# A change to a kernel

A Trainium2 kernel in raw Bass. Each change is traced through the code before it is run; then its result is given, and at the end why.

## The inputs

From the reference program:

~~~python
kernel_name = 'mk_flamingo_gated_d1_seqx_r8_a998d9'
~~~

The reference program's inputs, by name, type and shape:

~~~text
x: float32 [4, 256, 256]
ctx_1024: float32 [4, 256, 128]
g_xattn: float32 [1]
g_ffn: float32 [1]
L0_xattn_in_proj_w: float32 [256, 128]
L0_xattn_conv_w: float32 [256, 4]
L0_xattn_conv_b: float32 [256]
L0_xattn_x_proj_w: float32 [40, 256]
L0_xattn_dt_proj_w: float32 [256, 8]
L0_xattn_dt_proj_b: float32 [256]
L0_xattn_A_log: float32 [256, 16]
L0_xattn_D: float32 [256]
L0_ffn_gate_w: float32 [256, 8]
L0_ffn_w0: float32 [8, 256, 512]
L0_ffn_w1: float32 [8, 256, 512]
L0_ffn_wo: float32 [8, 512, 256]
L0_ffn_decoder_segment_ids: int32 [4, 256]
L0_ffn_decoder_positions: int32 [4, 256]
~~~

## The kernel

This version passes the check below. Parts that the changes do not touch are left out, as marked.

~~~python
from contextlib import ExitStack
import numpy as np
import concourse.bass as bass
from concourse import mybir
F32 = mybir.dt.float32
F32R = mybir.dt.float32r
I32 = mybir.dt.int32
U32 = mybir.dt.uint32
ALU = mybir.AluOpType
ACT = mybir.ActivationFunctionType
AX_X = mybir.AxisListType.X
P = 128
B, L, DX = 4, 256, 256
DM, DI, DS, DC, DR = 128, 256, 16, 4, 8
E, MH, TOPK = 8, 512, 2
TOK = B * L
NBLK = TOK // P
NQ = 2
QB = B // NQ
QT = QB * L
QBLK = QT // P
CH = P // DS
GRP = 64
NG = DI // GRP
TPG = GRP // CH
TPH = 2 * TPG
SLOTS = (TOK * TOPK - E) // P + E
EPS = 1e-5
PE_POST = (34, 44, 48, 51)
GATE_AT = (20, 36, 52)
RESIDUAL_AT = (38, 40)
VARIANCE_AT = 41
RSTD_AT = 43
BEST_AT = 53
PLACE_AT = 57
ROOT_AT = 42
NORM_AT = (44, 46)
XNT_AT = (48, 50)
LEAD = 4
ACT_UPPER = [(2, 1, 0), (2, 1, 1), (4, 1, 2), (4, 1, 3)] + [(4 * c + 4 + m // 2 * 2, c, m) for c in (2, 3) for m in range(4)]
POOL_LOWER = [(4, (1, 0)), (8, (1, 1)), (12, (2, 0)), (16, (2, 1)), (20, (3, 0))]
DVE_SPLIT = [(4, 1, 2), (6, 1, 3), (10, 2, None), (14, 3, None), (18, 2, 2), (18, 2, 3),
             (22, 3, 1), (22, 3, 2), (24, 3, 3)]
UNROLL = 6
DVE_EARLY = 3
DVE_MIDDLE = 5
WARM = (5, 1, 4, 3)
POOL_BLOCKS = (1, 3, 5)
DVE_BLOCKS = tuple(i for i in range(NBLK) if i not in POOL_BLOCKS)
DVE_W0 = 7
COLS = SLOTS + SLOTS % 2
AHEAD = 2
RING = 4
def build(nc, x, ctx_1024, g_xattn, g_ffn, in_proj_w, conv_w, conv_b, x_proj_w, dt_proj_w, dt_proj_b,
          A_log, D, gate_w, w0, w1, wo, out):
    stack = ExitStack()
    with stack:
        def sb(name, shape, dt=F32):
            return stack.enter_context(nc.sbuf_tensor(name, shape, dt))
        def sem(name):
            return stack.enter_context(nc.semaphore(name))
# ... lines 62 to 64 left out
        WO = sb("WO", [P, E, 4, DX])
        early = WO[:, :, :, :].rearrange("p e k n -> p (e k n)")
        taken = [0]
        def early_part(n):
            taken[0] += n
            return early[:, taken[0] - n:taken[0]]
# ... lines 71 to 75 left out
        flat = lambda t: t.rearrange("p a b -> p (a b)")
# ... lines 77 to 102 left out
        ones = sb("ones", [P, P])
        before = sb("before", [P, P])
# ... lines 105 to 134 left out
        result_id = sb("result_id", [P, NQ, TOPK, QBLK])
        iota_row = sb("iota_row", [P, P])
        spare_id = sb("spare_id", [P, 1])
        hot = sb("hot", [P, NQ, TOPK, QBLK, E])
        mask = sb("mask", [P, NQ, QBLK, E])
        rank = sb("rank", [P, NQ, QBLK, E])
        carry = sb("carry", [P, E, QBLK])
        blocksum = sb("blocksum", [P, NQ, E, QBLK])
        upto = sb("upto", [P, NQ, E, QBLK])
        count = sb("count", [P, NQ, E])
        iota_k = sb("iota_k", [P, E, NBLK])
        over = sb("over", [P, E, NBLK])
        tiles = sb("tiles", [P, E])
        tile_end = sb("tile_end", [P, E])
        first_slot = sb("first_slot", [P, E])
        iota_s = sb("iota_s", [P, SLOTS, E])
        iota_c = sb("iota_c", [P, 1, COLS])
        slot_f = sb("slot_f", [P, SLOTS])
        slot_tab = sb("slot_tab", [P, SLOTS], I32)
        picked = sb("picked", [P, NQ, TOPK, QBLK, E])
        rank_f = sb("rank_f", [P, NQ, TOPK, QBLK])
        rank_i = sb("rank_i", [P, NQ, TOPK, QBLK], I32)
        row_i = sb("row_i", [P, NQ, TOPK, QBLK], I32)
        row_f = sb("row_f", [P, NQ, TOPK, QBLK])
        tile_i = sb("tile_i", [P, NQ, TOPK, QBLK], I32)
        slot_of = sb("slot_of", [P, NQ * TOPK * QBLK])
        spare = sb("spare", [P, COLS])
        y_at = sb("y_at", [P, COLS], U32)
        x_at = sb("x_at", [P, COLS], U32)
        gap = sb("gap", [P, NBLK])
        egap = sb("egap", [P, NBLK])
        eden = sb("eden", [P, NBLK])
        wts = sb("wts", [P, TOPK, NBLK])
# ... lines 168 to 171 left out
        def overlay(name, shape, offset):
            return nc.alloc_sbuf_tensor_at(name, shape, F32R, offset=offset)
        x_tile = [spread_f[:, i * DX:(i + 1) * DX] for i in range(2)]
        row_hot = overlay("row_hot", [P, NQ * TOPK * QBLK, P], at_states)
        slot_id = overlay("slot_id", [P, NQ * TOPK * QBLK, COLS], at_hC + 2 * DX * 4)
# ... lines 177 to 186 left out
        PD = [stack.enter_context(nc.psum_tensor(f"PD{i}", [P, 512], F32)) for i in range(2)]
        PU = [stack.enter_context(nc.psum_tensor(f"PU{i}", [P, 512], F32)) for i in range(2)]
        PY = stack.enter_context(nc.psum_tensor("PY", [P, 2, QT], F32))
        PZ = [stack.enter_context(nc.psum_tensor(f"PZ{i}", [P, 512], F32)) for i in range(2)]
# ... lines 191 to 196 left out
        CONV = [bank[i] for i in (0, 1)]
        XI = [bank[i] for i in (2, 4)]
        DT = [bank[i][0:DR, :] for i in (5, 1)]
        BC = [[bank[6], bank[0]], [bank[5], bank[6]]]
        DRAW = [bank[i] for i in (3, 7, 2, 4)]
        x_rows = nc.dram_tensor("x_rows", [TOK, DX], F32, kind="Internal").ap()
        y_rows = nc.dram_tensor("y_rows", [TOPK * TOK + P, DX], F32, kind="Internal").ap()
# ... lines 204 to 220 left out
        x_stored, row_hot_ok, slot_id_ok, table_ps, y_at_ok, x_at_ok = map(
            sem, ("x_stored", "row_hot_ok", "slot_id_ok", "table_ps", "y_at_ok", "x_at_ok"))
        x2_ok, stats2_ok, std2_ok, rstd2_ok, xn_ok, xnT_ps, xnT_ok, logit_ps, logit_ok = map(
            sem, ("x2_ok", "stats2_ok", "std2_ok", "rstd2_ok", "xn_ok", "xnT_ps", "xnT_ok", "logit_ps", "logit_ok"))
        route, mask_ok, rank_ps, rank_out, egap_ok, slots_ok = map(
            sem, ("route", "mask_ok", "rank_ps", "rank_out", "egap_ok", "slots_ok"))
# ... lines 227 to 240 left out
        def part_of(c, m):
            k = m % 2
            return (d_parts, du_parts)[m // 2][:, 2 * c + k, :], (delta, du)[m // 2][c], k
        def upper(eng, copy, c, m):
            parts, src, k = part_of(c, m)
            rows = slice(GRP * k, GRP * (k + 1))
            eng.wait_ge((delta_ok, du_ok)[m // 2][c], 1)
            copy(parts[rows, :], src[rows, :]).then_inc(hi_ok[c], 1)
        def lower(eng, c, m, done):
            parts, src, k = part_of(c, m)
            rows, other = slice(GRP * k, GRP * (k + 1)), slice(GRP * (1 - k), GRP * (2 - k))
            eng.wait_ge(hi_ok[c], m + 1)
            eng.tensor_tensor(parts[other, :], src[rows, :], parts[rows, :], ALU.subtract).then_inc(done, 1)
        def split(eng, W, lo, hi, hi_ok, done, experts):
            for e in experts:
                eng.wait_ge(hi_ok, e + 1)
                eng.tensor_tensor(lo[:, e, :, :].rearrange("p k m -> p (k m)"), W[:, e, :, :].rearrange("p k m -> p (k m)"),
                                  hi[:, e, :, :].rearrange("p k m -> p (k m)"), ALU.subtract).then_inc(done, 1)
        def split_W0(eng, experts):
            split(eng, W0, W0_lo, W0_hi, W0_hi_ok, W0_split, experts)
        def split_W1(eng, experts):
            split(eng, W1, W1_lo, W1_hi, W1_hi_ok, W1_split, experts)
        def rows_hot(eng, q):
            n = TOPK * QBLK
            rf = row_f[:, q, :, :].rearrange("p k t -> p (k t)").rearrange("p (n o) -> p n o", o=1).to_broadcast((P, n, P))
            ri = iota_row[:, :].rearrange("p (o r) -> p o r", o=1).to_broadcast((P, n, P))
            eng.wait_ge(row_f_ok, q + 1)
            eng.tensor_tensor(row_hot[:, q * n:(q + 1) * n, :], ri, rf, ALU.is_equal).then_inc(row_hot_ok, 1)
        def delta_and_du(eng, c):
            eng.wait_ge(sp_ln_ok, c + 1)
            eng.wait_ge(base_ok, c + 1)
            eng.tensor_tensor(delta[c], sp_ln[c], sp_rest[c], ALU.add).then_inc(delta_ok[c], 1)
            eng.wait_ge(delta_ok[c], 1)
            eng.tensor_tensor(du[c], delta[c], u[:, c // 2, c % 2, :], ALU.mult).then_inc(du_ok[c], 1)
        @block.sync
        def _(sp):
# ... lines 277 to 351 left out
            def times_C(q, at, end):
                pool.wait_ge(bc_ok[q], 2)
                with pool.Fori(0, (end - at) // RING) as t:
                    for i in range(RING):
                        n = RING * t + (at + i)
                        pool.wait_ge(scan_done, n + 1 + AHEAD)
                        pool.wait_ge(y_done, n + 1)
                        pool.tensor_tensor(hC[:, i % 2, :], states[:, i, :], C_rep[:, q, :],
                                           ALU.mult).then_inc(hc_done, 1)
# ... lines 361 to 373 left out
            def x_gather(s):
                if s >= 2:
                    pool.wait_ge(xT_ps, s - 1)
                pool.indirect_dma_start(out=x_tile[s % 2], out_offset=None, in_=x_rows,
                                        in_offset=bass.IndirectOffsetOnAxis(ap=x_at[:, s:s + 1], axis=0)).then_inc(x_in[s % 2], 16)
# ... lines 379 to 416 left out
            def exp_table():
                act.activation(scratch[:, :], tg[0:1, 0:1], ACT.Exp).then_inc(table_ok, 1)
            def normed(b):
                act.wait_ge(rstd2_ok, 2)
                for i in range(2 * b, 2 * b + 2):
                    act.activation(xn[:, i, :], xs[:, i, :], ACT.Identity, bias=nmr[:, i:i + 1],
                                   scale=rstd[:, 1, i:i + 1]).then_inc(xn_ok, 1)
            def xnT_out(k):
                act.wait_ge(xnT_ps, k + 1)
                act.activation(xnT[:, k, :], PZ[k][:, :], ACT.Copy).then_inc(xnT_ok, 1)
            def upper_W(W, hi, e, done):
                act.activation(hi[:, e, :, :].rearrange("p k m -> p (k m)"), W[:, e, :, :].rearrange("p k m -> p (k m)"),
                               ACT.Copy).then_inc(done, 1)
            def silu_u(c):
                q, h = divmod(c, 2)
                if q:
                    act.wait_ge(taps_ok[h], DC)
                else:
                    act.wait_ge(conv_ps, c + 1)
                act.activation(u[:, q, h, :], u[:, q, h, :] if q else CONV[c], ACT.Silu, bias=cols[:, 0, h:h + 1]).then_inc(u_ok, 1)
            def silu_z(i):
                act.activation(zs[:, i, :], xs[:, i, :], ACT.Silu, bias=nmr[:, i:i + 1],
                               scale=rstd[:, 0, i:i + 1]).then_inc(zs_ok, 1)
# ... lines 440 to 467 left out
            def decay(at, end):
                with act.Fori(at // 2, end // 2) as t:
                    for i in range(2):
                        n = 2 * t + i
                        act.wait_ge(d_spread, n + 1)
                        act.wait_ge(scan_done, n + 1)
                        act.activation(dA[:, i, :].rearrange("p (b l) -> p b l", b=QB)[:, :, 1:L],
                                       PD[i][:, :].rearrange("p (b l) -> p b l", b=QB)[:, :, 1:L],
                                       ACT.Exp, scale=Aneg[:, bass.ds(n, 1)]).then_inc(exp_done, 1)
            def root(q):
                act.wait_ge(stats2_ok, (q + 1) * (2 * QBLK + 1))
                act.activation(std[:, 1, q * QBLK:(q + 1) * QBLK], vare[:, 1, q * QBLK:(q + 1) * QBLK], ACT.Sqrt).then_inc(std2_ok, 1)
# ... lines 480 to 519 left out
            def xT_out(s, i):
                act.wait_ge(xT_ps, s + 1)
                if not (isinstance(s, int) and s < 2):
                    act.wait_ge(u_ps, s - 1)
                act.activation(xT_hi[i].rearrange("p k t -> p (k t)"), bank[6][:, i * DX:(i + 1) * DX], ACT.Copy).then_inc(xT_ok, 1)
            def silu(s, i):
                act.wait_ge(g_ps, s + 1)
                if not (isinstance(s, int) and s < 2):
                    act.wait_ge(hidT_ps, s - 1)
                act.activation(hid[:, i, :], bank[i][:, :], ACT.Silu).then_inc(silu_ok, 1)
            def hidT_out(s, i):
                act.wait_ge(hidT_ps, s + 1)
                if not (isinstance(s, int) and s < 1):
                    act.wait_ge(y_ps, s)
                act.activation(hidT_hi[:, :, :].rearrange("p k t -> p (k t)"), bank[4 + i], ACT.Copy).then_inc(hidT_ok, 1)
            def WO_out(s):
                expert = act.value_load(slot_tab[0:1, bass.ds(s, 1)], min_val=0, max_val=E - 1)
                if not (isinstance(s, int) and s < 1):
                    act.wait_ge(y_ps, s)
                for h in range(2):
                    cut = slice(2 * h, 2 * h + 2)
                    act.activation(WO_hi[:, cut, :].rearrange("p k n -> p (k n)"),
                                   WO[:, bass.ds(expert, 1), cut, :].rearrange("p o k n -> p (o k n)"), ACT.Copy).then_inc(WO_ok, 1)
            def y_out_of_bank(s, i, reused):
                act.wait_ge(y_ps, s + 1)
                if reused is not None:
                    act.wait_ge(y_out[i], reused)
                act.activation(y_tile[i], bank[7][:, i * DX:(i + 1) * DX], ACT.Copy).then_inc(y_sb, 1)
            def expert_tile(s, i, reused):
                hidT_out(s, i)
                if not (isinstance(s, int) and s + 2 >= SLOTS):
                    xT_out(s + 2, i)
                if not (isinstance(s, int) and s < 1):
                    y_out_of_bank(s - 1, 1 - i, reused)
                if not (isinstance(s, int) and s + 1 >= SLOTS):
                    silu(s + 1, 1 - i)
                    WO_out(s + 1)
# ... lines 557 to 575 left out
        def _(pe):
# ... lines 577 to 606 left out
            def of_u(w, dest, q, done):
                for h in range(2):
                    mm = pe.matmul(dest, w[h], u[:, q, h, :], start=(h == 0), stop=(h == 1))
                mm.then_inc(done, 1)
            w_dt = [xprojT_dt[:, h, :] for h in range(2)]
            w_B, w_C = ([w[:, h, :, :].rearrange("p c n -> p (c n)") for h in range(2)] for w in (xprojT_B, xprojT_C))
            def delta_raw(q):
                pe.wait_ge(dt_ok, q + 1)
                for h in range(2):
                    pe.matmul(DRAW[2 * q + h], dtwT[:, h, :], dt_lo[:, q, :], start=True, stop=True).then_inc(draw_ps, 1)
# ... lines 617 to 629 left out
            def spread_tile(g, j, n):
                pe.wait_ge(exp_done, n + 1)
                pe.matmul(PD[j % 2][:, :], spread[:, j, :], d_parts[:, bass.ds(g, 1), :].rearrange("p o t -> p (o t)"),
                          start=True, stop=True).then_inc(d_spread, 1)
                pe.wait_ge(dbu_done, n + 1)
                pe.matmul(PU[j % 2][:, :], spread[:, j, :], du_parts[:, bass.ds(g, 1), :].rearrange("p o t -> p (o t)"),
                          start=True, stop=True).then_inc(du_spread, 1)
            def sum_states(h, j, n):
                pe.wait_ge(hc_done, n + 1 + RING)
                pe.matmul(PY[:, bass.ds(h, 1), :].rearrange("p o t -> p (o t)"), sum16[:, j, :], hC[:, j % 2, :],
                          start=(j == 0), stop=(j == TPH - 1)).then_inc(y_done, 1)
            def half(q, it, last=False, hooks={}):
                if q:
                    pe.wait_ge(gz_ok, it - 1)
                for j in range(TPH):
                    n = it * TPH + j
                    if j + LEAD < TPH or not last:
                        spread_tile(it * 2 + (j + LEAD) // TPG, (j + LEAD) % TPG, n + LEAD)
                    sum_states(it - 2 * q, j, n)
                    if j in hooks:
                        hooks[j]()
            def turn_gz(q):
                pe.wait_ge(gz_ok, 2 * q + 2)
                if q:
                    pe.wait_ge(rank_out, 1)
                for r in range(QB):
                    for l in range(2):
                        for h in range(2):
                            mm = pe.transpose(PZ[r][:, l * DX + h * P:l * DX + (h + 1) * P],
                                              zs[:, q * QBLK + 2 * r + h, l * P:(l + 1) * P], ident[:, :])
                    mm.then_inc(turned_ps, 1)
            def turn_xn(q):
                pe.wait_ge(xn1_ok if q else xn_ok, QBLK)
                for k in range(2):
                    for r in range(QBLK):
                        mm = pe.transpose(PZ[k][:, r * P:(r + 1) * P], xn[:, q * QBLK + r, k * P:(k + 1) * P], ident[:, :])
                    mm.then_inc(xnT_ps, 1)
            def router(q):
                pe.wait_ge(xnT1_ok if q else xnT_ok, 2)
                for r in range(QBLK):
                    for k in range(2):
                        mm = pe.matmul(PZ[1][:, r * E:(r + 1) * E], xnT[:, k, r * P:(r + 1) * P], gate_sb[:, k, :],
                                       start=(k == 0), stop=(k == 1))
                mm.then_inc(logit_ps, 1)
            def ranks(q):
                pe.wait_ge(mask_ok, q + 1)
                m = mask[:, q, :, :].rearrange("p t e -> p (t e)")
                pe.matmul(PZ[0][:, 0:QBLK * E], before[:, :], m, start=True, stop=True)
                pe.matmul(PZ[0][:, 64:64 + QBLK * E], ones[:, :], m, start=True, stop=True).then_inc(rank_ps, 1)
            pe.wait_ge(spread_ok, 1)
            pe.wait_ge(abs_ok, 4)
# ... lines 681 to 684 left out
            def parts_of(c):
                pe.wait_ge(hi_ok[c], 4)
                pe.wait_ge(pool_lo, 2 + sum(part[0] <= c for _, part in POOL_LOWER))
                pe.wait_ge(dve_lo[c], 2 if c == 0 else sum(part == c and m is not None for _, part, m in DVE_SPLIT))
            parts_of(0)
            for j in range(LEAD):
# ... lines 691 to 697 left out
            def keep_warm(n):
                for _ in range(n):
                    pe.matmul(PD[0][:, :], ident[:, :], WO[:, 0, 0:2, :].rearrange("p k n -> p (k n)"), start=True, stop=True)
            pe.wait_ge(ld["w"], 16 * 3 * E)
            pe.wait_ge(exp_done, NQ * 2 * TPH + AHEAD)
            turn_gz(1)
            keep_warm(WARM[0])
            turn_xn(1)
            router(1)
            keep_warm(WARM[1])
            ranks(1)
            keep_warm(WARM[2])
            pe.wait_ge(row_hot_ok, NQ)
            pe.wait_ge(slot_id_ok, 1)
            n = NQ * TOPK * QBLK
            for j in range(n):
                mm = pe.matmul(PZ[1][:, 0:COLS], row_hot[:, j, :], slot_id[:, j, :], start=(j == 0), stop=(j == n - 1))
            mm.then_inc(table_ps, 1)
            keep_warm(WARM[3])
            pe.wait_ge(slots_ok, 1)
            pe.wait_ge(ld["w"], 16 * 3 * E)
            def x_turn(s, i, loaded):
                pe.wait_ge(x_in[i], loaded)
                if not (isinstance(s, int) and s < 1):
                    pe.wait_ge(xT_split, s)
                for k in range(2):
                    mm = pe.transpose(bank[6][:, i * DX + k * P:i * DX + (k + 1) * P], x_tile[i][:, k * P:(k + 1) * P], ident[:, :])
                mm.then_inc(xT_ps, 1)
            def product(hi, lo, dest, i, expert, done):
                terms = [(x, w, k) for x, w in ((xT_hi, hi), (xT_hi, lo), (xT_lo, hi)) for k in range(2)]
                for n, (x, w, k) in enumerate(terms):
                    mm = pe.matmul(dest[i][:, :], x[i][:, k, :], w[:, bass.ds(expert, 1), k, :].rearrange("p o m -> p (o m)"),
                                   start=(n == 0), stop=(n == len(terms) - 1))
                mm.then_inc(done, 1)
            def gate(s, i, expert):
                pe.wait_ge(xT_split, s + 1)
                if not (isinstance(s, int) and s < 2):
                    pe.wait_ge(silu_ok, s - 1)
                product(W0_hi, W0_lo, bank[0:2], i, expert, g_ps)
            def up(s, i, expert):
                if not (isinstance(s, int) and s < 2):
                    pe.wait_ge(hid_ok, s - 1)
                product(W1_hi, W1_lo, bank[2:4], i, expert, u_ps)
            def hid_turn(s, i):
                pe.wait_ge(hid_ok, s + 1)
                if not (isinstance(s, int) and s < 2):
                    pe.wait_ge(hidT_split, s - 1)
                for k in range(4):
                    mm = pe.transpose(bank[4 + i][:, k * P:(k + 1) * P], hid[:, i, k * P:(k + 1) * P], ident[:, :])
                mm.then_inc(hidT_ps, 1)
# ... lines 748 to 761 left out
            def expert_of(s):
                return pe.value_load(slot_tab[0:1, bass.ds(s, 1)], min_val=0, max_val=E - 1)
            def step(s, i, loaded, turn=True, nxt=True):
                if nxt:
                    follows = expert_of(s + 1)
                if turn:
                    x_turn(s + 2, i, loaded)
                hid_turn(s, i)
                if nxt:
                    gate(s + 1, 1 - i, follows)
                    up(s + 1, 1 - i, follows)
                down(s, i)
# ... lines 774 to 789 left out
        def _(dve):
# ... lines 791 to 793 left out
            for h in range(2):
                for k in range(DC):
                    dve.tensor_scalar(tapw[:, h, k, :], inw[:, h, :], convw[:, h, k:k + 1], None, ALU.mult).then_inc(tapw_ok, 1)
            for q in range(NQ):
                dve.wait_ge(ctxT_ps, 4 * (q + 1))
# ... lines 799 to 805 left out
            dve.wait_ge(stats_ok, 2 * NBLK)
            dve.tensor_scalar(vare[:, 0, :], mv[:, 0, :, 1], EPS, None, ALU.add).then_inc(stats_ok, 1)
            def tap(h, back):
                q_u = u[:, 1, h, :].rearrange("p (b l) -> p b l", b=QB)
                xi = XI[h].rearrange("p (b l) -> p b l", b=QB)
                w = convw[:, h, DC - 1 - back:DC - back]
                if back == 0:
                    dve.wait_ge(xi_ps, h + 1)
                    dve.tensor_scalar(q_u, xi, w, None, ALU.mult).then_inc(taps_ok[h], 1)
                else:
                    dve.wait_ge(taps_ok[h], back)
                    dve.scalar_tensor_tensor(out=q_u[:, :, back:], in0=xi[:, :, 0:L - back], scalar=w, in1=q_u[:, :, back:],
                                             op0=ALU.mult, op1=ALU.add).then_inc(taps_ok[h], 1)
            tap(0, 0)
            tap(1, 0)
# ... lines 821 to 823 left out
            dve.scalar_tensor_tensor(out=nmr[:, :], in0=mv[:, 0, :, 0], scalar=-1.0, in1=rstd[:, 0, :],
                                     op0=ALU.mult, op1=ALU.mult).then_inc(rstd_ok, 1)
            dve.wait_ge(smallT_ps, 1)
            dve.tensor_copy(cols[:, :, :].rearrange("p v h -> p (v h)"), cols_ps).then_inc(cols_ok, 1)
# ... lines 828 to 839 left out
            def dt_out(q):
                dve.wait_ge(dt_ps, q + 1)
                dve.tensor_copy(dt_lo[:, q, :], DT[q]).then_inc(dt_ok, 1)
            def bc_out(n):
                dve.wait_ge(bc_ps, n + 1)
                dve.tensor_copy((B_rep, C_rep)[n][:, 0, :], BC[0][n]).then_inc(bc_ok[0], 1)
            def relu(c):
                dve.wait_ge(draw_ps, c + 1)
                dve.tensor_scalar(sp_relu[c], DRAW[c], cols[:, 1, c % 2:c % 2 + 1], 0.0, ALU.add, ALU.max).then_inc(relu_ok, 1)
            def rounding(q):
                for c in (2 * q, 2 * q + 1):
                    dve.wait_ge(sp_exp_ok, c + 1)
                    dve.tensor_scalar(sp_rest[c], sp_exp[c], 1.0, None, ALU.add).then_inc(one_plus, 1)
                for c in (2 * q, 2 * q + 1):
                    dve.wait_ge(one_plus, c + 1)
                    dve.scalar_tensor_tensor(out=sp_rest[c], in0=sp_rest[c], scalar=1.0, in1=sp_exp[c],
                                             op0=ALU.subtract, op1=ALU.subtract).then_inc(rest_ok, 1)
            dt_out(0)
            dt_out(1)
# ... lines 859 to 861 left out
            for k in range(NQ):
                dve.tensor_scalar(Aneg[:, k * NG * TPG:(k + 1) * NG * TPG], Aexp[:, :], -1.0, None, ALU.mult).then_inc(Aneg_ok, 1)
            relu(2)
            relu(3)
# ... lines 866 to 878 left out
            def drive(q, j, n):
                dve.wait_ge(du_spread, n + 1)
                dve.wait_ge(hc_done, n + 1)
                dve.tensor_tensor(states[:, j, :], PU[j % 2][:, :], B_rep[:, q, :], ALU.mult).then_inc(dbu_done, 1)
            def scan(j, n):
                dve.wait_ge(exp_done, n + 1 + AHEAD)
                dve.wait_ge(dbu_done, n + 1 + AHEAD)
                dve.tensor_tensor_scan(states[:, j, :], dA[:, j % 2, :], states[:, j, :], 0.0,
                                       ALU.mult, ALU.add).then_inc(scan_done, 1)
            def drive_and_scan(q, j, n):
                if q < NQ:
                    drive(q, (j + 1) % RING, n + 1)
                scan(j, n)
            def tiles_to(q, at, end):
                last = (q + 1) * 2 * TPH - 1
                turns = (min(end, last) - at) // RING
                if turns:
                    with dve.Fori(0, turns) as t:
                        for i in range(RING):
                            drive_and_scan(q, (at + i) % RING, RING * t + (at + i))
                for n in range(at + RING * turns, end):
                    drive_and_scan(q + (n == last), n % RING, n)
                return end
            def run(q, at, *work):
                for after, do in work:
                    at = tiles_to(q, at, after)
                    do()
                tiles_to(q, at, (q + 1) * 2 * TPH)
            def gated(q, h, it):
                dve.wait_ge(y_done, AHEAD + (it + 1) * TPH)
                if it:
                    dve.wait_ge(gz_ok, it)
                yb = PY[:, bass.ds(h, 1), :].rearrange("p o t -> p (o t)")
                uh = u[:, q, bass.ds(h, 1), :].rearrange("p o t -> p (o t)")
                dve.scalar_tensor_tensor(out=skip[:, :], in0=uh, scalar=cols[:, 2, bass.ds(h, 1)], in1=yb,
                                         op0=ALU.mult, op1=ALU.add).then_inc(skip_ok, 1)
                dve.wait_ge(skip_ok, it + 1)
                zh = zs[:, :, :].rearrange("p (r h) l -> p h r l", h=2)[:, bass.ds(h, 1), 2 * q:2 * q + 2, :].rearrange("p o r l -> p (o r) l")
                dve.tensor_tensor(zh, skip[:, :].rearrange("p (r l) -> p r l", r=QB), zh, ALU.mult).then_inc(gz_ok, 1)
            def residual(q, r):
                b = q * QB + r
                dve.wait_ge(turned_ps, b + 1)
                xb = xs[:, 2 * b:2 * b + 2, :].rearrange("p t d -> p (t d)")
                dve.scalar_tensor_tensor(out=xb, in0=PZ[r][:, :], scalar=tg[:, 0:1], in1=xb,
                                         op0=ALU.mult, op1=ALU.add).then_inc(x2_ok, 1)
                dve.wait_ge(x2_ok, b + 1)
                for i in range(2 * b, 2 * b + 2):
                    dve.bn_stats(stats[:, 1, i, :], xs[:, i, :]).then_inc(stats2_ok, 1)
            def variance(q):
                base = q * (2 * QBLK + 1)
                cut = slice(q * QBLK, (q + 1) * QBLK)
                dve.wait_ge(stats2_ok, base + QBLK)
                for i in range(q * QBLK, (q + 1) * QBLK):
                    dve.bn_aggr(mv[:, 1, i, :], stats[:, 1, i, :]).then_inc(stats2_ok, 1)
                dve.wait_ge(stats2_ok, base + 2 * QBLK)
                dve.tensor_scalar(vare[:, 1, cut], mv[:, 1, cut, 1], EPS, None, ALU.add).then_inc(stats2_ok, 1)
            def normed(q):
                cut = slice(q * QBLK, (q + 1) * QBLK)
                dve.wait_ge(std2_ok, q + 1)
                dve.reciprocal(rstd[:, 1, cut], std[:, 1, cut]).then_inc(rstd2_ok, 1)
                dve.wait_ge(rstd2_ok, 2 * q + 1)
                dve.scalar_tensor_tensor(out=nmr[:, cut], in0=mv[:, 1, cut, 0], scalar=-1.0, in1=rstd[:, 1, cut],
                                         op0=ALU.mult, op1=ALU.mult).then_inc(rstd2_ok, 1)
            steps = [0]
            def link(ins):
                ins.then_inc(route, 1)
                steps[0] += 1
                dve.wait_ge(route, steps[0])
            def best_two(q):
                cut = slice(q * QBLK, (q + 1) * QBLK)
                dve.wait_ge(logit_ps, q + 1)
                link(dve.tensor_copy(logits[:, cut, :].rearrange("p t e -> p (t e)"), PZ[1][:, 0:QBLK * E]))
                for r in range(QBLK):
                    ins = dve.max(top[:, q * QBLK + r, :], logits[:, q * QBLK + r, :])
                    if r < QBLK - 1:
                        ins.then_inc(route, 1)
                        steps[0] += 1
                link(ins)
                for r in range(QBLK):
                    ins = dve.max_index(topi[:, q * QBLK + r, :], top[:, q * QBLK + r, :], logits[:, q * QBLK + r, :])
                    if r < QBLK - 1:
                        ins.then_inc(route, 1)
                        steps[0] += 1
                link(ins)
                link(dve.tensor_copy(topf[:, cut, :], topi[:, cut, 0:TOPK]))
                for k in range(TOPK):
                    ins = dve.tensor_tensor(hot[:, q, k, :, :], iota_e[:, :, :], topf[:, cut, k:k + 1].to_broadcast((P, QBLK, E)), ALU.is_equal)
                    if k == 0:
                        ins.then_inc(route, 1)
                        steps[0] += 1
                link(ins)
                dve.tensor_tensor(mask[:, q, :, :], hot[:, q, 0, :, :], hot[:, q, 1, :, :], ALU.add).then_inc(mask_ok, 1)
            def places(q):
                dve.wait_ge(rank_ps, q + 1)
                dve.wait_ge(consts, 20)
                sums = blocksum[:, q, :, :]
                dve.tensor_copy(rank[:, q, :, :].rearrange("p t e -> p (t e)"), PZ[0][:, 0:QBLK * E]).then_inc(rank_out, 1)
                dve.wait_ge(rank_out, 2 * q + 1)
                dve.tensor_copy(sums, PZ[0][:, 64:64 + QBLK * E].rearrange("p (t e) -> p e t", e=E)).then_inc(rank_out, 1)
                dve.wait_ge(rank_out, 2 * q + 2)
                link(dve.tensor_tensor_scan(upto[:, q, :, :].rearrange("p e t -> p (e t)"), carry[:, :, :].rearrange("p e t -> p (e t)"),
                                            sums.rearrange("p e t -> p (e t)"), 0.0, ALU.mult, ALU.add))
                if q == 0:
                    link(dve.tensor_copy(count[:, 0, :], upto[:, 0, :, QBLK - 1]))
                else:
                    link(dve.tensor_tensor(count[:, 1, :], upto[:, 1, :, QBLK - 1], count[:, 0, :], ALU.add))
                link(dve.tensor_tensor(upto[:, q, :, :], upto[:, q, :, :], sums, ALU.subtract))
                link(dve.tensor_tensor(rank[:, q, :, :], rank[:, q, :, :], upto[:, q, :, :].rearrange("p e t -> p t e"), ALU.add))
                if q:
                    link(dve.tensor_tensor(rank[:, q, :, :], rank[:, q, :, :],
                                           count[:, 0, :].rearrange("p (o e) -> p o e", o=1).to_broadcast((P, QBLK, E)), ALU.add))
                for k in range(TOPK):
                    ins = dve.tensor_tensor(picked[:, q, k, :, :], hot[:, q, k, :, :], rank[:, q, :, :], ALU.mult)
                    if k == 0:
                        ins.then_inc(route, 1)
                        steps[0] += 1
                link(ins)
                flat_q = lambda t: t[:, q, :, :].rearrange("p k t -> p (k t)")
                link(dve.tensor_reduce(flat_q(rank_f), picked[:, q, :, :, :].rearrange("p k t e -> p (k t) e"), AX_X, ALU.add))
                link(dve.tensor_copy(rank_i[:, q, :, :], rank_f[:, q, :, :]))
                link(dve.tensor_scalar(row_i[:, q, :, :], rank_i[:, q, :, :], P - 1, None, ALU.bitwise_and))
                dve.tensor_copy(row_f[:, q, :, :], row_i[:, q, :, :]).then_inc(row_f_ok, 1)
            dve.sem_inc(dbu_done, AHEAD)
            drive(0, 0, 0)
            split_c = [(after, lambda c=c, m=m: delta_and_du(dve, c) if m is None else lower(dve, c, m, dve_lo[c]))
                       for after, c, m in DVE_SPLIT]
            run(0, 0, *sorted([*split_c, (GATE_AT[0], lambda: gated(0, 0, 0))], key=lambda w: w[0]))
            run(1, 2 * TPH, (GATE_AT[1], lambda: gated(0, 1, 1)), (RESIDUAL_AT[0], lambda: residual(0, 0)),
                (RESIDUAL_AT[1], lambda: residual(0, 1)), (VARIANCE_AT, lambda: variance(0)), (RSTD_AT, lambda: normed(0)),
                (GATE_AT[2], lambda: gated(1, 0, 2)),
                (BEST_AT, lambda: best_two(0)), (PLACE_AT, lambda: places(0)))
            gated(1, 1, 3)
            residual(1, 0)
            residual(1, 1)
            variance(1)
            normed(1)
            for i in range(QBLK, NBLK):
                dve.tensor_scalar(xn[:, i, :], xs[:, i, :], mv[:, 1, i, 0:1], rstd[:, 1, i:i + 1],
                                  ALU.subtract, ALU.mult).then_inc(xn1_ok, 1)
            dve.wait_ge(xnT_ps, 2 * NQ - 1)
            dve.tensor_copy(xnT[:, 0, :], PZ[0][:, :]).then_inc(xnT1_ok, 1)
            split_W0(dve, range(DVE_EARLY))
            best_two(1)
            rows_hot(dve, 0)
            places(1)
            rows_hot(dve, 1)
            cnt = count[:, 1, :].rearrange("p (e o) -> p e o", o=1).to_broadcast((P, E, NBLK))
            link(dve.tensor_tensor(over[:, :, :], cnt, iota_k[:, :, :], ALU.is_gt))
            link(dve.tensor_reduce(tiles[:, :], over[:, :, :], AX_X, ALU.add))
            link(dve.tensor_tensor_scan(tile_end[:, :], ones[:, 0:E], tiles[:, :], 0.0, ALU.mult, ALU.add))
            link(dve.tensor_tensor(first_slot[:, :], tile_end[:, :], tiles[:, :], ALU.subtract))
            n = NQ * TOPK * QBLK
            hot_n = hot[:, :, :, :, :].rearrange("p q k t e -> p (q k t) e")
            picked_n = picked[:, :, :, :, :].rearrange("p q k t e -> p (q k t) e")
            of_n = lambda t: t[:, :, :, :].rearrange("p q k t -> p (q k t)")
            link(dve.tensor_tensor(picked_n, hot_n, first_slot[:, :].rearrange("p (o e) -> p o e", o=1).to_broadcast((P, n, E)), ALU.mult))
            link(dve.tensor_reduce(slot_of[:, :], picked_n, AX_X, ALU.add))
            link(dve.tensor_scalar(of_n(tile_i), of_n(rank_i), P.bit_length() - 1, None, ALU.logical_shift_right))
            link(dve.tensor_copy(of_n(rank_f), of_n(tile_i)))
            link(dve.tensor_tensor(slot_of[:, :], slot_of[:, :], of_n(rank_f), ALU.add))
            wide = lambda t: t.rearrange("p (n o) -> p n o", o=1).to_broadcast((P, n, COLS))
            link(dve.tensor_tensor(slot_id[:, :, :], iota_c[:, :, :].to_broadcast((P, n, COLS)), wide(slot_of[:, :]), ALU.is_equal))
            dve.tensor_tensor(slot_id[:, :, :], slot_id[:, :, :], wide(of_n(result_id)), ALU.mult).then_inc(slot_id_ok, 1)
            dve.tensor_tensor(gap[:, :], top[:, :, 1], top[:, :, 0], ALU.subtract).then_inc(gap_ok, 1)
            link(dve.tensor_tensor(ended[:, :, :], iota_s[:, :, :],
                                   tile_end[:, :].rearrange("p (o e) -> p o e", o=1).to_broadcast((P, SLOTS, E)), ALU.is_ge))
            link(dve.tensor_reduce(slot_f[:, :], ended[:, :, :], AX_X, ALU.add))
            link(dve.tensor_scalar(slot_f[:, :], slot_f[:, :], float(E - 1), None, ALU.min))
            dve.tensor_copy(slot_tab[:, :], slot_f[:, :]).then_inc(slots_ok, 1)
            split_W0(dve, range(DVE_EARLY, DVE_MIDDLE))
            dve.wait_ge(table_ps, 1)
            link(dve.tensor_scalar(spare[:, :], PZ[1][:, 0:COLS], 0.0, spare_id[:, 0:1], ALU.is_equal, ALU.mult))
            dve.scalar_tensor_tensor(out=y_at[:, :], in0=PZ[1][:, 0:COLS], scalar=-1.0, in1=spare[:, :],
                                     op0=ALU.add, op1=ALU.add).then_inc(y_at_ok, 1)
            dve.wait_ge(y_at_ok, 1)
            dve.tensor_scalar(x_at[:, :], y_at[:, :], TOK - 1, None, ALU.bitwise_and).then_inc(x_at_ok, 1)
            dve.wait_ge(egap_ok, 1)
            link(dve.tensor_scalar(eden[:, :], egap[:, :], 1.0, None, ALU.add))
            link(dve.reciprocal(eden[:, :], eden[:, :]))
            link(dve.tensor_scalar(wts[:, 0, :], eden[:, :], tg[:, 1:2], None, ALU.mult))
            dve.tensor_tensor(wts[:, 1, :], wts[:, 0, :], egap[:, :], ALU.mult).then_inc(wts_ok, 1)
            split_W0(dve, range(DVE_MIDDLE, DVE_W0))
            def split_x(s, i):
                dve.wait_ge(xT_ok, s + 1)
                dve.tensor_tensor(xT_lo[i].rearrange("p k t -> p (k t)"), bank[6][:, i * DX:(i + 1) * DX],
                                  xT_hi[i].rearrange("p k t -> p (k t)"), ALU.subtract).then_inc(xT_split, 1)
            def hidden(s, i):
                dve.wait_ge(silu_ok, s + 1)
                dve.wait_ge(u_ps, s + 1)
                dve.tensor_tensor(hid[:, i, :], bank[2 + i][:, :], hid[:, i, :], ALU.mult).then_inc(hid_ok, 1)
            def split_hidT(s, i):
                dve.wait_ge(hidT_ok, s + 1)
                dve.tensor_tensor(hidT_lo[:, :, :].rearrange("p k t -> p (k t)"), bank[4 + i],
                                  hidT_hi[:, :, :].rearrange("p k t -> p (k t)"), ALU.subtract).then_inc(hidT_split, 1)
            def split_WO(s):
                expert = dve.value_load(slot_tab[0:1, bass.ds(s, 1)], min_val=0, max_val=E - 1)
                for h in range(2):
                    cut = slice(2 * h, 2 * h + 2)
                    dve.wait_ge(WO_ok, 2 * s + h + 1)
                    dve.tensor_tensor(WO_lo[:, cut, :].rearrange("p k n -> p (k n)"),
                                      WO[:, bass.ds(expert, 1), cut, :].rearrange("p o k n -> p (o k n)"),
                                      WO_hi[:, cut, :].rearrange("p k n -> p (k n)"), ALU.subtract).then_inc(WO_split, 1)
            split_x(0, 0)
            split_x(1, 1)
# ... lines 1083 to 1098 left out
            for n, i in enumerate(DVE_BLOCKS):
                dve.wait_ge(fetched[i // 2], 16 * TOPK)
                for k in range(TOPK):
                    if k:
                        dve.wait_ge(comb[0], n + 1)
                    dve.scalar_tensor_tensor(out=xs[:, i, :], in0=got[k][:, i, :], scalar=wts[:, k, i:i + 1],
                                             in1=xs[:, i, :], op0=ALU.mult, op1=ALU.add).then_inc(comb[k], 1)
INPUTS = ("x", "ctx_1024", "g_xattn", "g_ffn", "L0_xattn_in_proj_w", "L0_xattn_conv_w", "L0_xattn_conv_b",
          "L0_xattn_x_proj_w", "L0_xattn_dt_proj_w", "L0_xattn_dt_proj_b", "L0_xattn_A_log", "L0_xattn_D",
          "L0_ffn_gate_w", "L0_ffn_w0", "L0_ffn_w1", "L0_ffn_wo")
def kernel(**inputs):
# ... lines 1110 to 1113 left out
    for name in INPUTS:
        a = np.ascontiguousarray(inputs[name])
        arrays["in_" + name] = a
        args.append(nc.dram_tensor("in_" + name, a.shape, mybir.dt.from_np(a.dtype), kind="ExternalInput").ap())
    out = nc.dram_tensor("out", (B, L, DX), F32, kind="ExternalOutput").ap()
# ... lines 1119 to 1122 left out
~~~

## The check

Each version is built for the chip and then run in the instruction-level simulator with its race detector on. The run must end, and the outputs must be finite and agree with the reference within bounds. A version can fail by a data race, a semaphore race, a deadlock, NaN or inf, wrong values, a read of memory that it has not written, or a refusal by the build. The simulator fills memory that was never written with NaN and refuses most reads of bytes that still belong to an earlier tile.

## Change 1, to the kernel above

~~~diff
--- before.py
+++ after.py
@@ -152,6 +152,7 @@
         slot_f = sb("slot_f", [P, SLOTS])
         slot_tab = sb("slot_tab", [P, SLOTS], I32)
         picked = sb("picked", [P, NQ, TOPK, QBLK, E])
+        first_of = sb("first_of", [P, NQ * TOPK * QBLK, E])
         rank_f = sb("rank_f", [P, NQ, TOPK, QBLK])
         rank_i = sb("rank_i", [P, NQ, TOPK, QBLK], I32)
         row_i = sb("row_i", [P, NQ, TOPK, QBLK], I32)
@@ -651,7 +652,7 @@
             def turn_gz(q):
                 pe.wait_ge(gz_ok, 2 * q + 2)
                 if q:
-                    pe.wait_ge(rank_out, 1)
+                    pe.wait_ge(rank_out, 2)
                 for r in range(QB):
                     for l in range(2):
                         for h in range(2):
@@ -707,10 +708,11 @@
             keep_warm(WARM[1])
             ranks(1)
             keep_warm(WARM[2])
-            pe.wait_ge(row_hot_ok, NQ)
             pe.wait_ge(slot_id_ok, 1)
             n = NQ * TOPK * QBLK
             for j in range(n):
+                if j % (n // NQ) == 0:
+                    pe.wait_ge(row_hot_ok, j // (n // NQ) + 1)
                 mm = pe.matmul(PZ[1][:, 0:COLS], row_hot[:, j, :], slot_id[:, j, :], start=(j == 0), stop=(j == n - 1))
             mm.then_inc(table_ps, 1)
             keep_warm(WARM[3])
@@ -968,36 +970,77 @@
                         steps[0] += 1
                 link(ins)
                 dve.tensor_tensor(mask[:, q, :, :], hot[:, q, 0, :, :], hot[:, q, 1, :, :], ALU.add).then_inc(mask_ok, 1)
+            def mark(ins):
+                ins.then_inc(route, 1)
+                steps[0] += 1
+                return steps[0]
+            def need(step):
+                dve.wait_ge(route, step)
             def places(q):
+                last = q == NQ - 1
                 dve.wait_ge(rank_ps, q + 1)
                 dve.wait_ge(consts, 20)
-                sums = blocksum[:, q, :, :]
-                dve.tensor_copy(rank[:, q, :, :].rearrange("p t e -> p (t e)"), PZ[0][:, 0:QBLK * E]).then_inc(rank_out, 1)
+                sums, rk, hot_q = blocksum[:, q, :, :], rank[:, q, :, :], picked[:, q, :, :, :]
+                earlier = count[:, 0, :].rearrange("p (o e) -> p o e", o=1).to_broadcast((P, QBLK, E))
+                n = NQ * TOPK * QBLK
+                of_n = lambda t: t[:, :, :, :].rearrange("p q k t -> p (q k t)")
+                dve.tensor_copy(sums, PZ[0][:, 64:64 + QBLK * E].rearrange("p (t e) -> p e t", e=E)).then_inc(rank_out, 1)
+                in_bank = PZ[0][:, 0:QBLK * E].rearrange("p (t e) -> p t e", e=E)
+                if last:
+                    dve.tensor_tensor(rk, in_bank, earlier, ALU.add).then_inc(rank_out, 1)
+                else:
+                    dve.tensor_copy(rk, in_bank).then_inc(rank_out, 1)
                 dve.wait_ge(rank_out, 2 * q + 1)
-                dve.tensor_copy(sums, PZ[0][:, 64:64 + QBLK * E].rearrange("p (t e) -> p e t", e=E)).then_inc(rank_out, 1)
+                up = mark(dve.tensor_tensor_scan(upto[:, q, :, :].rearrange("p e t -> p (e t)"), carry[:, :, :].rearrange("p e t -> p (e t)"),
+                                                 sums.rearrange("p e t -> p (e t)"), 0.0, ALU.mult, ALU.add))
+                need(up)
+                if last:
+                    counted = mark(dve.tensor_tensor(count[:, 1, :], upto[:, q, :, QBLK - 1], count[:, 0, :], ALU.add))
+                else:
+                    counted = mark(dve.tensor_copy(count[:, 0, :], upto[:, q, :, QBLK - 1]))
+                before_block = mark(dve.tensor_tensor(sums, upto[:, q, :, :], sums, ALU.subtract))
+                if last:
+                    need(counted)
+                    cnt = count[:, 1, :].rearrange("p (e o) -> p e o", o=1).to_broadcast((P, E, NBLK))
+                    exceeded = mark(dve.tensor_tensor(over[:, :, :], cnt, iota_k[:, :, :], ALU.is_gt))
+                need(before_block)
                 dve.wait_ge(rank_out, 2 * q + 2)
-                link(dve.tensor_tensor_scan(upto[:, q, :, :].rearrange("p e t -> p (e t)"), carry[:, :, :].rearrange("p e t -> p (e t)"),
-                                            sums.rearrange("p e t -> p (e t)"), 0.0, ALU.mult, ALU.add))
-                if q == 0:
-                    link(dve.tensor_copy(count[:, 0, :], upto[:, 0, :, QBLK - 1]))
-                else:
-                    link(dve.tensor_tensor(count[:, 1, :], upto[:, 1, :, QBLK - 1], count[:, 0, :], ALU.add))
-                link(dve.tensor_tensor(upto[:, q, :, :], upto[:, q, :, :], sums, ALU.subtract))
-                link(dve.tensor_tensor(rank[:, q, :, :], rank[:, q, :, :], upto[:, q, :, :].rearrange("p e t -> p t e"), ALU.add))
-                if q:
-                    link(dve.tensor_tensor(rank[:, q, :, :], rank[:, q, :, :],
-                                           count[:, 0, :].rearrange("p (o e) -> p o e", o=1).to_broadcast((P, QBLK, E)), ALU.add))
+                ranked = mark(dve.tensor_tensor(rk, rk, sums.rearrange("p e t -> p t e"), ALU.add))
+                if last:
+                    need(exceeded)
+                    tiled = mark(dve.tensor_reduce(tiles[:, :], over[:, :, :], AX_X, ALU.add))
+                need(ranked)
                 for k in range(TOPK):
-                    ins = dve.tensor_tensor(picked[:, q, k, :, :], hot[:, q, k, :, :], rank[:, q, :, :], ALU.mult)
-                    if k == 0:
-                        ins.then_inc(route, 1)
-                        steps[0] += 1
-                link(ins)
-                flat_q = lambda t: t[:, q, :, :].rearrange("p k t -> p (k t)")
-                link(dve.tensor_reduce(flat_q(rank_f), picked[:, q, :, :, :].rearrange("p k t e -> p (k t) e"), AX_X, ALU.add))
-                link(dve.tensor_copy(rank_i[:, q, :, :], rank_f[:, q, :, :]))
-                link(dve.tensor_scalar(row_i[:, q, :, :], rank_i[:, q, :, :], P - 1, None, ALU.bitwise_and))
+                    chosen = mark(dve.tensor_tensor(picked[:, q, k, :, :], hot[:, q, k, :, :], rk, ALU.mult))
+                if last:
+                    need(tiled)
+                    ends = mark(dve.tensor_tensor_scan(tile_end[:, :], ones[:, 0:E], tiles[:, :], 0.0, ALU.mult, ALU.add))
+                need(chosen)
+                flat = lambda t: t[:, q, :, :].rearrange("p k t -> p (k t)")
+                summed = mark(dve.tensor_reduce(flat(rank_f), hot_q.rearrange("p k t e -> p (k t) e"), AX_X, ALU.add))
+                if last:
+                    need(ends)
+                    starts = mark(dve.tensor_tensor(first_slot[:, :], tile_end[:, :], tiles[:, :], ALU.subtract))
+                need(summed)
+                whole = mark(dve.tensor_copy(rank_i[:, q, :, :], rank_f[:, q, :, :]))
+                if last:
+                    need(starts)
+                    hot_n = hot[:, :, :, :, :].rearrange("p q k t e -> p (q k t) e")
+                    first = mark(dve.tensor_tensor(first_of[:, :, :], hot_n, first_slot[:, :].rearrange("p (o e) -> p o e", o=1).to_broadcast((P, n, E)), ALU.mult))
+                need(whole)
+                in_tile = mark(dve.tensor_scalar(row_i[:, q, :, :], rank_i[:, q, :, :], P - 1, None, ALU.bitwise_and))
+                before_it = mark(dve.tensor_scalar(tile_i[:, q, :, :], rank_i[:, q, :, :], P.bit_length() - 1, None, ALU.logical_shift_right))
+                if last:
+                    slots = mark(dve.tensor_reduce(slot_of[:, :], first_of[:, :, :], AX_X, ALU.add))
+                need(before_it)
+                before_it = mark(dve.tensor_copy(rank_f[:, q, :, :], tile_i[:, q, :, :]))
                 dve.tensor_copy(row_f[:, q, :, :], row_i[:, q, :, :]).then_inc(row_f_ok, 1)
+                if last:
+                    need(max(slots, before_it))
+                    link(dve.tensor_tensor(slot_of[:, :], slot_of[:, :], of_n(rank_f), ALU.add))
+                    wide = lambda t: t.rearrange("p (n o) -> p n o", o=1).to_broadcast((P, n, COLS))
+                    link(dve.tensor_tensor(slot_id[:, :, :], iota_c[:, :, :].to_broadcast((P, n, COLS)), wide(slot_of[:, :]), ALU.is_equal))
+                    dve.tensor_tensor(slot_id[:, :, :], slot_id[:, :, :], wide(of_n(result_id)), ALU.mult).then_inc(slot_id_ok, 1)
             dve.sem_inc(dbu_done, AHEAD)
             drive(0, 0, 0)
             split_c = [(after, lambda c=c, m=m: delta_and_du(dve, c) if m is None else lower(dve, c, m, dve_lo[c]))
@@ -1022,23 +1065,6 @@
             rows_hot(dve, 0)
             places(1)
             rows_hot(dve, 1)
-            cnt = count[:, 1, :].rearrange("p (e o) -> p e o", o=1).to_broadcast((P, E, NBLK))
-            link(dve.tensor_tensor(over[:, :, :], cnt, iota_k[:, :, :], ALU.is_gt))
-            link(dve.tensor_reduce(tiles[:, :], over[:, :, :], AX_X, ALU.add))
-            link(dve.tensor_tensor_scan(tile_end[:, :], ones[:, 0:E], tiles[:, :], 0.0, ALU.mult, ALU.add))
-            link(dve.tensor_tensor(first_slot[:, :], tile_end[:, :], tiles[:, :], ALU.subtract))
-            n = NQ * TOPK * QBLK
-            hot_n = hot[:, :, :, :, :].rearrange("p q k t e -> p (q k t) e")
-            picked_n = picked[:, :, :, :, :].rearrange("p q k t e -> p (q k t) e")
-            of_n = lambda t: t[:, :, :, :].rearrange("p q k t -> p (q k t)")
-            link(dve.tensor_tensor(picked_n, hot_n, first_slot[:, :].rearrange("p (o e) -> p o e", o=1).to_broadcast((P, n, E)), ALU.mult))
-            link(dve.tensor_reduce(slot_of[:, :], picked_n, AX_X, ALU.add))
-            link(dve.tensor_scalar(of_n(tile_i), of_n(rank_i), P.bit_length() - 1, None, ALU.logical_shift_right))
-            link(dve.tensor_copy(of_n(rank_f), of_n(tile_i)))
-            link(dve.tensor_tensor(slot_of[:, :], slot_of[:, :], of_n(rank_f), ALU.add))
-            wide = lambda t: t.rearrange("p (n o) -> p n o", o=1).to_broadcast((P, n, COLS))
-            link(dve.tensor_tensor(slot_id[:, :, :], iota_c[:, :, :].to_broadcast((P, n, COLS)), wide(slot_of[:, :]), ALU.is_equal))
-            dve.tensor_tensor(slot_id[:, :, :], slot_id[:, :, :], wide(of_n(result_id)), ALU.mult).then_inc(slot_id_ok, 1)
             dve.tensor_tensor(gap[:, :], top[:, :, 1], top[:, :, 0], ALU.subtract).then_inc(gap_ok, 1)
             link(dve.tensor_tensor(ended[:, :, :], iota_s[:, :, :],
                                    tile_end[:, :].rearrange("p (o e) -> p o e", o=1).to_broadcast((P, SLOTS, E)), ALU.is_ge))
~~~

### Trace

1. The hunks in the diff's order.
 - `first_of`: a new SBUF tensor [P, 16, 8] F32, which is 512 B a partition.
 - `turn_gz`: for q = 1 the wait on `rank_out` rises from 1 to 2.
 - PE table loop: the wait `row_hot_ok` >= NQ becomes two waits inside the loop, at j = 0 and j = 8. PZ[1], `row_hot` and `slot_id` are touched.
 - `mark`/`need`: `mark` increments `route` and returns the count; `need` waits for a count.
 - `places`: reordered. It touches, among others, PZ[0], `rank_out`, `blocksum`, `rank`, `upto`, `count`, `over`, `tiles`, `tile_end`, `first_slot`, `picked`, `rank_f`, `rank_i`, `row_i`, `row_f`, `tile_i`, `first_of`, `slot_of` and `slot_id`. `route`, `row_f_ok` and `slot_id_ok` are raised.
 - After `rows_hot(dve, 1)`: the block that computed slots is removed, because it moved into `places(1)`.

2. `first_of` space. The growth is 512 B. The total cannot be formed, since many allocations and the overlay offsets are left out. Nothing printed shows an overflow.

3. `rank_out` and `turn_gz`. In `places(0)` the copy into `sums` takes it to 1 and the copy into `rk` takes it to 2. In `places(1)` the values are 3 and 4. `turn_gz(1)` overwrites PZ[0] and waits for 2, so both PZ[0] reads of q = 0 are done. It runs before `ranks(1)`, and both increments come from `places(0)`, which depends only on `ranks(0)`. Can it deadlock? No: value 2 is reached without anything that follows `turn_gz(1)`. Within DVE, `wait_ge(rank_out, 2 * q + 1)` gives 1 and 3, the `sums` copy, before the scan. `2 * q + 2` gives 2 and 4 before `rk` is read again. Both hold.

4. The table loop on PE. n = 2*2*4 = 16, so n // NQ = 8. At j = 0 the wait is for 1, and at j = 8 it is for 2. `rows_hot(q)` writes rows 8q to 8q+7 and raises `row_hot_ok` by one. j = 0..7 read the first half, j = 8..15 the second. `slot_id_ok` is now raised inside `places(1)`, before `rows_hot(dve, 1)`. Neither DVE step waits for PE's table matmuls, so no cycle forms. The accumulation keeps start at j = 0 and stop at j = 15, and no other matmul writes PZ[1] between them.

5. First part of `places`, q = 0. `up` marks the scan, and `need(up)` precedes the copy into `count[:, 0, :]` and the subtraction into `sums`. The subtraction writes over its own input elementwise, and the scan that read `sums` has finished. `need(before_block)` covers `counted` as well, since `counted` has the smaller count and DVE is a strict FIFO by the Trainium skill's PSUM page. Then `rk` gets `sums` added, and `need(ranked)` precedes the products.

6. First part, q = 1. `rk` = PZ[0] + `earlier`, with one PSUM operand, which is legal on VectorE. `count[:, 0, :]` was waited for in step 5. All values are small integers, so the changed order of additions is exact. `need(counted)` precedes `over`, `need(exceeded)` precedes `tiles`, `need(tiled)` precedes `tile_end`, and `need(ends)` precedes `first_slot`. Each reader has its wait.

7. Middle of `places`, q = 1, with counts. Let `starts` = S. Then `whole` = S+1, from `mark(dve.tensor_copy(rank_i...))`. `need(starts)` waits for S. The product `first = mark(dve.tensor_tensor(first_of...))` is S+2. `need(whole)` waits for S+1 only. `in_tile` = S+3 and the shift `before_it` = S+4; both read `rank_i`, which is ready.

8. Next comes `slots = mark(dve.tensor_reduce(slot_of[:, :], first_of[:, :, :], AX_X, ALU.add))`, count S+5. It reads all of `first_of`, written by S+2. What wait stands between the two? The last wait issued is `need(whole)`, for S+1, which is met while S+2 may still be running. The next one, `need(before_it)` for S+4, is issued after the reduce. The name `first` is used nowhere after it is assigned. So no wait on S+2 precedes the read.

9. Does the engine's own order close it? The two instructions between them, the mask and the shift, read `rank_i` and write `row_i` and `tile_i`, and wait for nothing. The Trainium skill's VectorE page says the DRAIN does not make a same-engine read-after-write safe, and that the compiler treats one as needing a semaphore. It also says that one intervening DVE op removed the stale read in the measured cases. So on silicon the value may well be right, but that is a measured timing and not an ordering by semaphore. The removed block had `link` around the product before its `tensor_reduce`, and `link` waited for it. The move dropped that wait.

10. Could an instruction between them be held for the earlier one? The page's held rule turns on start quadrants. All these operands cover P = 128 partitions and start in quadrant 0, so none is held on that ground. Nothing closes the suspicion: write S+2 and read S+5 of `first_of` are unordered.

11. The remainder. `need(before_it)` at S+4 covers `in_tile`, so `row_f` reads a finished `row_i`. It also precedes the copy of `tile_i` into `rank_f[:, q]`, whose earlier reader `whole` is done. `need(max(slots, before_it))` covers the reduce and that last copy, and the q = 0 half of `rank_f` lies earlier in the count. The `slot_id` chain uses `link`. `slot_id` overlays part of hC; `gated(1, 1, 3)` has waited for all of `y_done`, so the PE reads of hC are past. `tile_end`, read later for `ended`, was written at `ends` and waited for. Of the removed local names, no printed line after the block uses one.

12. Weighing. Waits, counts and numerics hold everywhere except at `first_of`, where the reduce follows the product without any wait for it. The missing order is in the program text, so it is met on every schedule, and values would probably still be finite and right. The forecast is that the race detector reports the write and read of `first_of` on DVE as unordered. The remaining doubt is whether the detector counts the two intervening instructions as order.

Verdict before the run: it fails with a data race (chance of passing: 8 in 100).

### Result

The version failed with a data race.

~~~text
RaceCondition: Single-core race (core 0)
READ(first_of) without proper synchronization with prior op WRITE(first_of) which is DVE instruction #314, but this READ is only synchronized with DVE instructions through #313.
Prior Instruction I-3530 : DVE TensorTensor wait:S[route]>=46 out=[dt.float32@first_of_set:[[128, 128], [1, 128]]] in=[dt.float32@hot_set:[[128, 128], [1, 128]], dt.float32@first_slot_set:[[8, 128], [0, 16], [1, 8]]] op=AluOpType.mult  update:S[route]++1
Current Instruction I-3534 : DVE TensorReduce out=[dt.float32@slot_of_set:[[16, 128], [1, 16]]] in=[dt.float32@first_of_set:[[128, 128], [8, 16], [1, 8]]] op=AluOpType.add axis=AxisListType.X  update:S[route]++1
~~~

## Trying a fix

Steps 8 and 9 found this fault. I-3530, DVE #314, is the product that waits for 46 and raises `route` to 48; I-3534 is the reduce, covered only through #313, the `whole` copy. The repair must wait for `first`, 48, before the reduce.

~~~diff
--- before.py
+++ after.py
@@ -1032,4 +1032,5 @@
                 before_it = mark(dve.tensor_scalar(tile_i[:, q, :, :], rank_i[:, q, :, :], P.bit_length() - 1, None, ALU.logical_shift_right))
                 if last:
+                    need(first)
                     slots = mark(dve.tensor_reduce(slot_of[:, :], first_of[:, :, :], AX_X, ALU.add))
                 need(before_it)
~~~

The wait for `first` stands directly before the only reader of `first_of` and counts the product's increment. That increment is issued earlier on DVE, so no deadlock arises, and `need` changes neither later counts nor space. The other producer and reader pairs in `places` have their waits. The remaining risk is a fault later than the reported read, in the `slot_id` chain or the split `row_hot_ok` waits, though both trace as ordered. Chance of passing: 93 in 100.

The patched version passed the check.

The pass confirms that `need(first)` orders the pair and that no later fault stops the check; the patched version was not run on a chip. The patch cures the fault and gives up only the reduce's possible overlap with the product. The mask and the shift may still overlap it, and the rest of the change stays. "The repair must wait for `first`, 48" is too strict: `need(before_it)`, for 50, placed before the reduce would cover it too.

## Why change 1 failed

The deciding rule is the message's: the read needs synchronization with the prior write, even on one engine. The Trainium skill's VectorE page agrees that the DRAIN does not make such a read safe. In the kernel above, the product went into `picked_n` inside `link`, which waited for it. Since one intervening DVE op removed the measured stale reads and here two intervene, harm on a chip is unclear.

The trace in hindsight. The forecast was right, and for the right cause: steps 8 and 9 decided it.

Step 3 is false in saying that `places(0)` "depends only on `ranks(0)`": it also has `dve.wait_ge(consts, 20)`. Step 9 is false in saying that the mask and the shift "wait for nothing": `need(whole)` stands before the mask. Neither changes the finding.

The result settles step 12's doubt: the detector does not count two intervening DVE instructions as order. Step 11's closing of the `slot_id` overlay rests partly on left-out lines; the patched version passed with the same code there.

To carry over. When chained `link` calls are split into `mark` and `need` to interleave two chains on VectorE, check for each read that some wait before it, not necessarily the last one, reaches the count returned by its writer's `mark` or a later count. A `mark` result that is assigned and never used, like `first`, deserves a look.
